# A change to a kernel

A Trainium2 kernel in raw Bass. Each change is traced through the code before it is run; then its result is given, and at the end why.

## The inputs

The reference program's inputs, by name, type and shape:

~~~text
x: float32 [16, 512, 1024]
ctx_2048: float32 [16, 512, 1024]
L0_xattn_ssm_kernel: float32 [64, 1024]
L0_xattn_D: float32 [64]
L0_ffn_router_w: float32 [1024, 32]
L0_ffn_router_bias: float32 [32]
L0_ffn_w_gate: float32 [32, 1024, 512]
L0_ffn_w_up: float32 [32, 1024, 512]
L0_ffn_w_down: float32 [32, 512, 1024]
L0_ffn_sw_gate: float32 [1024, 1024]
L0_ffn_sw_up: float32 [1024, 1024]
L0_ffn_sw_down: float32 [1024, 1024]
~~~

## The kernel

This version passes the check below. Parts that the changes do not touch are left out, as marked.

~~~python
import concourse.bass as bass
from concourse import mybir
from contextlib import ExitStack
F32 = mybir.dt.float32
F32R = mybir.dt.float32r
I32 = mybir.dt.int32
ALU = mybir.AluOpType
ACT = mybir.ActivationFunctionType
AXX = mybir.AxisListType.X
P = 128
B, CH, L = 16, 512, 1024
HD = 8
# ... lines 13 to 25 left out
NTILE = NTOK // P
EPS = 1e-5
E, EG, GSZ, TKG, K = 32, 8, 4, 4, 8
I, SI = 512, 1024
SCALE = 2.5
RB = 8
LIST = NTOK
LROWS = LIST // P
EXPERT_TILES = NTOK * K // P + E
# ... lines 35 to 37 left out
TCOLS = -(-EXPERT_TILES // P)
NE = E + SI // I
GU, DN = 4, 2
UNITS = GU + DN
SQ = 32
QUADS = P // SQ
KX, KH = L // P, I // P
C_ID, C_TRI, C_ONE = 0, 128, 256
C_GT = 384
C_EB = C_GT + EG * EG
C_TOK = C_EB + E
C_T = C_TOK + RB
C_EPS = C_T + TCOLS
C_QUAD = C_EPS + 1
C_N = C_QUAD + 1
# ... lines 53 to 71 left out
class Chain:
    def __init__(self, sem):
        self.sem, self.n = sem, 0
    def link(self, eng, ins):
        ins.then_inc(self.sem, 1)
        self.n += 1
        eng.wait_ge(self.sem, self.n)
    def restart(self, eng):
        eng.sem_clear(self.sem)
        self.n = 0
class Step:
    def __init__(self, block, u):
        self.block, self.u = block, u
    def n(self, k):
        return 8 * self.block + (self.u - k)
# ... lines 87 to 90 left out
    def on(self, k):
        return not isinstance(self.block, int) or 0 <= self.n(k) < 64
    def past(self, k):
        return self.n(k) if not isinstance(self.block, int) else min(max(self.n(k), 0), 64)
FETCH, NORM, INS, KVS, CONV, TAIL, OUT, ROUTE = -1, 0, 1, 1, 2, 3, 3, 4
LOOPED = (2, 7)
BLOCKS = 9
STEPS = 68
def walk(eng, step, chain=None):
    for block in range(LOOPED[0]):
        for u in range(8):
            step(Step(block, u))
    with eng.Fori(0, LOOPED[1] - LOOPED[0]) as turn:
        block = turn + LOOPED[0]
# ... lines 105 to 110 left out
    for block in range(LOOPED[1], BLOCKS):
        for u in range(8):
            if 8 * block + u < STEPS:
                step(Step(block, u))
def wait(eng, sem, value):
    if not isinstance(value, int) or value > 0:
# ... lines 117 to 124 stand in the diff
def load_weights(sp, raw, w_ld, gate_up, down, before_unit):
    for q in range(GU):
        before_unit(q)
        sp.dma_start(raw[:, 2 * q:2 * q + 2, :], gate_up[:, 2 * q:2 * q + 2, :]).then_inc(w_ld[q], 16)
    for q in range(DN):
        before_unit(GU + q)
        sp.dma_start(raw[:, KX + 2 * q:KX + 2 * q + 2, :], down[:, 2 * q:2 * q + 2, :])\
            .then_inc(w_ld[GU + q], 16)
def expert_weights(A, e):
    one = slice(e, e + 1) if isinstance(e, int) else bass.ds(e, 1)
    return [A[k][one].rearrange("o p k i -> (o p) k i") for k in ("w_gu", "w_dn")]
# ... lines 136 to 141 stand in the diff
    es = ExitStack()
    with es:
        def sb(name, shape, dt=F32):
            return es.enter_context(nc.sbuf_tensor(name, shape, dt))
        def sem(name):
            return es.enter_context(nc.semaphore(name))
# ... lines 148 to 162 left out
        mv_in = sb("mv_in", [P, 2])
# ... lines 164 to 170 stand in the diff
        kp_lo = klo[0][0:HEADS, 0:2, :].rearrange("p a b -> p (a b)")
        zero = osb[0][:, :, :].rearrange("p m t -> p (m t)")
        def view(t, block, at, dims):
            v = t[:, block, at:at + 1]
            return bass.AP(tensor=v.tensor, offset=v.offset, ap=[list(v.ap[0])] + dims)
        yps = [es.enter_context(nc.psum_tensor(f"yps{i}", [P, 2, 512], F32)) for i in range(2)]
        y4 = es.enter_context(nc.psum_tensor("y4", [P, LB, HALF], F32))
        ps = es.enter_context(nc.psum_tensor("ps", [P, 2 * 512], F32))
        pss = es.enter_context(nc.psum_tensor("pss", [P, 512], F32))
        setup_ld, kp_zero, kp_ready = sem("setup_ld"), sem("kp_zero"), sem("kp_ready")
        kp_high, kp_low = sem("kp_high"), sem("kp_low")
        kpad_st, lists_st = sem("kpad_st"), sem("lists_st")
# ... lines 183 to 192 left out
        y_mm, y4_mm, y_used, y4_used = sem("y_mm"), sem("y4_mm"), sem("y_used"), sem("y4_used")
# ... lines 194 to 201 stand in the diff
            sp.dma_start(xin[0][:, :], head_rows(x, 0)).then_inc(x_ld[0], 16)
            sp.dma_start(kp[:, P - 1:P - 1 + L], kern).then_inc(setup_ld, 16)
            sp.dma_start(sd_in[0:HEADS, 0:1], dvec.rearrange("(h o) -> h o", o=1)).then_inc(setup_ld, 16)
            sp.dma_start(con[:, :], A["con"]).then_inc(setup_ld, 16)
# ... lines 206 to 209 left out
            sp.dma_start(lists.rearrange("(r n) c -> r (n c)", n=P), A["blank"].to_broadcast([E * LROWS, 2 * P]))\
                .then_inc(lists_st, 16)
# ... lines 212 to 219 left out
            def step(s):
# ... lines 221 to 240 left out
                if s.on(OUT):
# ... lines 242 to 244 left out
                    sp.dma_start(xnd[bass.ds(s.n(OUT) * P, P), :], xn2[s.slot(OUT)][:, :])\
                        .then_inc(xn_st[s.slot(OUT)], 16)
            walk(sp, step)
# ... lines 248 to 254 stand in the diff
                if not s.on(KVS):
# ... lines 256 to 277 left out
            def step(s):
# ... lines 279 to 281 left out
                pair_products(s, 2)
# ... lines 283 to 288 stand in the diff
        def _(act):
            def kv_higher(s, q):
# ... lines 291 to 295 left out
                act.activation(khi[i][:, 2 * q:2 * q + 2, :], kv[q % 2][:, :, :], ACT.Copy).then_inc(kv_high, 1)
# ... lines 297 to 311 left out
            def step(s):
# ... lines 313 to 331 left out
                if s.on(OUT):
                    n = s.n(OUT)
                    act.wait_ge(out_added, n + 1)
                    wait(act, scale_out, n)
# ... lines 336 to 343 stand in the diff
                    wait(act, xn_st[s.slot(OUT)], 16 * s.half(OUT))
# ... lines 345 to 350 stand in the diff
            act.wait_ge(kpad_st, 32)
            walk(act, step)
        @block.vector
        def _(dve):
            seq = Chain(dve_seq)
            def link(ins):
                seq.link(dve, ins)
# ... lines 358 to 403 left out
            def step(s):
# ... lines 405 to 413 left out
                    scale_and_shift(sd_in, mv_in).then_inc(scale_in, 1)
# ... lines 415 to 420 stand in the diff
                    dve.wait_ge(r_ld[s.slot(OUT)], 16 * (s.half(OUT) + 1))
                    dve.wait_ge(out_mm, n + 1)
                    dve.tensor_tensor(xr[:, :], xr[:, :], ps[:, :], ALU.add).then_inc(out_added, 1)
# ... lines 424 to 426 left out
                if s.on(OUT):
# ... lines 428 to 440 stand in the diff
            dve.tensor_tensor(kp_lo, kp, kp_hi.bitcast(F32), ALU.subtract).then_inc(kp_low, 1)
            dve.wait_ge(kp_low, 1)
            dve.wait_ge(lists_st, 48)
            walk(dve, step, seq)
        @block.tensor
        def _(pe):
            def conv(s, g):
# ... lines 448 to 458 left out
                for lb in (2 * g, 2 * g + 1):
                    for d in range(lb + 1):
                        c = slice(d * P, (d + 1) * P)
                        for i, (tt, kk) in enumerate(passes):
                            last = pe.matmul(yps[g % 2][:, lb % 2, :], tt[sl][:, c], kk[sl][:, lb - d, 0:MAIN],
                                             start=(d == 0 and i == 0), stop=(d == lb and i == 2))
                last.then_inc(y_mm, 1)
            def conv_opposite(s):
# ... lines 467 to 473 left out
                for d in range(LB):
                    c = slice(d * P, (d + 1) * P)
                    for i, (tt, kk) in enumerate(passes):
                        last = pe.matmul(y4[:, d:LB, :], tt[sl][:, c], kk[sl][:, 0:LB - d, MAIN:COLS],
                                         start=(d == 0 and i == 0), stop=(d == LB - 1 and i == 2))
                last.then_inc(y4_mm, 1)
            def step(s):
                conv(s, 0)
                if s.on(INS):
# ... lines 483 to 486 left out
                    for m in range(LB):
                        last = pe.transpose(ps[:, m * P:(m + 1) * P],
# ... lines 489 to 492 left out
                if s.on(ROUTE):
# ... lines 494 to 496 left out
                    for m in range(LB):
                        last = pe.transpose(ps[:, m * P:(m + 1) * P],
                                            xn2[s.slot(ROUTE)][:, m * P:(m + 1) * P], ident)
                    last.then_inc(x2T_mm, 1)
                conv(s, 2)
                if s.on(OUT):
                    pe.wait_ge(reduced, GROUPS * (s.n(OUT) + 1))
                    wait(pe, q_copied, s.past(INS) + int(s.on(INS)))
                    wait(pe, x2T_copied, s.past(ROUTE) + int(s.on(ROUTE)))
                    for m in range(LB):
                        last = pe.transpose(ps[:, m * P:(m + 1) * P], osb[s.slot(OUT)][:, m, :], ident)
                    last.then_inc(out_mm, 1)
# ... lines 509 to 525 stand in the diff
    def routed(self, k=0):
        return self.part(k) is None
    def n(self, k=0):
        return self.first + self.u + k + 2 * self.turn
    def r(self, k=0):
        return self.n(k) - R0
    def slot(self, k=0):
        return (self.first + self.u + k) % 2
    def half(self, k=0):
        return (self.first + self.u + k) // 2 + self.turn
    def rhalf(self, k=0):
# ... lines 537 to 559 stand in the diff
    for t in range(R0 - 4, R0 + 2):
        tile(Tile(t))
    for first, end in ((R0, R1), (R1, TILES)):
# ... lines 563 to 565 left out
def feed_forward(nc, A, keep):
    xnd, acc, lists, out = A["xnd"], A["x2d"], A["lists"], A["out"]
# ... lines 568 to 570 left out
    with es:
        def sb(name, shape, dt=F32):
# ... lines 573 to 579 stand in the diff
        xg = [sb(f"xg{i}", [P, QUADS, L // QUADS]) for i in range(2)]
        xhi, xlo = sb("xhi", [P, KX, P], F32R), sb("xlo", [P, KX, P], F32R)
        hb = sb("hb", [P, I])
# ... lines 583 to 602 stand in the diff
        ex = sb("ex", [P, TCOLS])
        at = sb("at", [P, TCOLS])
        rowf = sb("rowf", [P, TCOLS])
# ... lines 606 to 610 left out
        own = [sb(f"own{i}", [P, 2], I32) for i in range(2)]
        yidx = [sb(f"yidx{i}", [P, 1], I32) for i in range(2)]
        gps = es.enter_context(nc.psum_tensor("gps", [P, 512], F32))
        ups = es.enter_context(nc.psum_tensor("ups", [P, 512], F32))
        yps = es.enter_context(nc.psum_tensor("yps", [P, 1024], F32))
# ... lines 616 to 629 stand in the diff
        own_ld = [sem(f"own_ld{i}") for i in range(2)]
        half_x_ld, x_ld = [sem(f"half_x_ld{i}") for i in range(2)], [sem(f"xg_ld{i}") for i in range(2)]
        y_st = [sem(f"y_st{i}") for i in range(2)]
        half_st, out_st = [sem(f"half_st{i}") for i in range(2)], [sem(f"out_st{i}") for i in range(2)]
        acc_ld = [sem(f"acc_ld{i}") for i in range(2)]
        pool_turns = sem("pool_turns2")
        gu_mm, down_mm = sem("gu_mm"), sem("down_mm")
        x_turned, h_turned, h_st, h_ld = sem("x_turned"), sem("h_turned"), sem("h_st"), sem("h_ld")
        silu_done, h_done = sem("silu_done"), sem("h_done")
# ... lines 639 to 646 stand in the diff
            return eng.value_load(table[0:1, bass.ds(r * FIELDS + what, 1)], min_val=0, max_val=most)
        def turn_of(eng, c, k=0):
            part = c.part(k)
# ... lines 650 to 657 left out
        def _(sp):
# ... lines 659 to 667 left out
            def store_half(n, i):
# ... lines 669 to 678 left out
            def pass_on(store, stored, first, end, ahead=0):
                with sp.Fori(0, (end - first) // 2) as turn:
                    for i in range(2):
                        n = first + 2 * turn + i
                        if ahead:
                            load_rows(n + ahead, (i + ahead) % 2)
                        store(n, i)
                        sp.wait_ge(stored[i], 16 * (first // 2 + turn + 1))
                        fetch(n + 2, i)
# ... lines 688 to 690 left out
            for i in range(2):
# ... lines 692 to 704 stand in the diff
                store_half(NTILE - 2 + i, i)
            with sp.Fori(2, NE) as e:
# ... lines 707 to 717 left out
        def _(pool):
# ... lines 719 to 752 left out
            def add_rows(c):
                i, before = c.slot(-1), c.rhalf(-1) + c.slot(-1)
# ... lines 755 to 766 left out
                pool.indirect_dma_start(out=acc, in_=yrow[i][:, :], in_offset=None,
                                        out_offset=bass.IndirectOffsetOnAxis(ap=yidx[i][:, 0:1], axis=0),
                                        compute_op=ALU.add).then_inc(y_st[i], 16)
            def tile(c):
                if c.on(3) and c.routed(3):
                    load_list(c, 3)
                if c.on(2) and c.part(2) != 0:
                    bring(c, 2)
                if c.on() and c.routed():
# ... lines 776 to 796 stand in the diff
            def split_dn(e):
                for q in range(DN):
                    act.wait_ge(w_ld[GU + q], 16 * (e + 1))
                    act.activation(whi[:, KX + 2 * q:KX + 2 * q + 2, :], raw[:, KX + 2 * q:KX + 2 * q + 2, :],
                                   ACT.Copy).then_inc(hi_dn, 1)
            def x_high(t):
                act.wait_ge(x_turned, t + 1)
                wait(act, gu_mm, t)
                act.activation(xhi[:, :, :], xt[:, :, :], ACT.Copy).then_inc(x_hi, 1)
# ... lines 806 to 815 left out
            def tile(c):
                t = c.n()
                if c.on(1):
                    x_high(c.n(1))
                if c.on():
                    act.wait_ge(gu_mm, t + 1)
                    wait(act, h_st, 16 * QUADS * t)
                    act.activation(hb[:, :], gps[:, :], ACT.Silu).then_inc(silu_done, 1)
                if c.on(1):
                    new_weights(act, c, 1, split_gu)
                if c.on():
                    spread_h(t, c.slot())
                if c.on(-1) and c.routed(-1):
                    i = c.slot(-1)
                    act.wait_ge(half_st[i], 16 * NTILE // 2)
                    act.wait_ge(own_ld[i], 16 * (c.rhalf(-1) + 1))
                    act.wait_ge(down_mm, t)
                    wait(act, y_st[i], 16 * c.rhalf(-1))
                    act.activation(yrow[i][:, 0:512], yps[:, 0:512], ACT.Copy,
                                   scale=own[i][:, 1:2].bitcast(F32)).then_inc(y_act, 1)
                if c.on():
                    collect_h(t, c.slot())
                    act.wait_ge(h_ld, 16 * (t + 1))
                    wait(act, down_mm, t)
# ... lines 840 to 849 stand in the diff
        def _(dve):
# ... lines 851 to 941 stand in the diff
                link(dve.tensor_scalar(nt[:, :], nti[:, :], 1.0, None, ALU.max))
                link(dve.tensor_tensor_scan(tend[:, :], con[:, C_ONE:C_ONE + E], nt[:, :], 0.0,
                                            ALU.mult, ALU.add))
# ... lines 945 to 953 left out
                link(dve.tensor_scalar(rowf[:, :], ex[:, :], float(LROWS), None, ALU.mult))
                dve.tensor_scalar(tab[:, :, F_EXPERT], ex[:, :], 1.0, None, ALU.add)
                dve.tensor_scalar(tab[:, :, F_FIRST], at[:, :], 0.0, None, ALU.is_equal)
# ... lines 957 to 964 stand in the diff
            def split_dn(e):
# ... lines 966 to 969 left out
            def x_turn(c, k):
                i = c.slot(k)
                if c.part(k) == 0:
                    dve.wait_ge(half_x_ld[i], 16 * QUADS * (c.half(k) + 1))
# ... lines 974 to 981 left out
            def tile(c):
                t = c.n()
                if c.on(1):
                    x_low(c.n(1))
                if c.on():
                    dve.wait_ge(silu_done, t + 1)
                    dve.tensor_tensor(hp[:, :], hb[:, :], ups[:, :], ALU.mult).then_inc(h_done, 1)
                    dve.wait_ge(h_done, t + 1)
                    dve.transpose(hb[:, :], hp[:, :]).then_inc(h_turned, 1)
                if c.on(1):
                    new_weights(dve, c, 1, split_gu)
                if c.on(2):
                    x_turn(c, 2)
                i = c.slot(-1)
                if c.on(-1) and c.routed(-1):
                    dve.wait_ge(half_st[i], 16 * NTILE // 2)
                    dve.wait_ge(own_ld[i], 16 * (c.rhalf(-1) + 1))
                    dve.wait_ge(down_mm, t)
                    wait(dve, y_st[i], 16 * c.rhalf(-1))
                    dve.tensor_scalar(yrow[i][:, 512:1024], yps[:, 512:1024], own[i][:, 1:2].bitcast(F32), None,
                                      ALU.mult).then_inc(y_dve, 1)
                elif c.on(-1):
                    part = c.part(-1)
                    dve.wait_ge(acc_ld[i], 16 * (c.half(-1) - part * (R1 - R0) // 2 + 1))
# ... lines 1006 to 1027 stand in the diff
        def _(pe):
            def three(hi, lo, chunk, outs, first, last_one):
# ... lines 1030 to 1035 left out
            def tile(c):
                t = c.n()
                if c.on():
                    e = turn_of(pe, c)
                    pe.wait_ge(x_lo, t + 1)
                    wait(pe, h_done, t)
                    for m in range(KX):
                        if m % 2 == 0:
                            pe.wait_ge(lo_gu, GU * e + m // 2 + 1)
                        last = three(xhi[:, m, :], xlo[:, m, :], m, (gps[:, :], ups[:, :]),
# ... lines 1046 to 1052 stand in the diff
                        .then_inc(rank_mm, 1)
                if c.on(-1):
                    e = turn_of(pe, c, -1)
                    pe.wait_ge(h_lo, t)
                    if c.routed(-2) and c.on(-2):
                        wait(pe, y_act, c.r(-1))
                    wait(pe, y_dve, c.n(-1))
                    for m in range(KH):
                        if m % 2 == 0:
                            pe.wait_ge(lo_dn, DN * e + m // 2 + 1)
# ... lines 1063 to 1069 stand in the diff
    A = dict(x=x, ctx=ctx, kern=kern, dvec=dvec, rw=rw, bias=bias, w_gu=w_gu, w_dn=w_dn, con=con_d,
             blank=blank, out=out)
    A["kph"] = nc.dram_tensor("kph", (HEADS, L + P), F32).ap()
    A["kpl"] = nc.dram_tensor("kpl", (HEADS, L + P), F32).ap()
    A["x2d"] = nc.dram_tensor("x2d", (NTOK + P, L), F32).ap()
    A["xnd"] = nc.dram_tensor("xnd", (NTOK + P, L), F32).ap()
    A["lists"] = nc.dram_tensor("lists", (E * LIST, 2), I32).ap()
    A["hsd"] = nc.dram_tensor("hsd", (2, P, QUADS, P), F32).ap()
    A["tabd"] = nc.dram_tensor("tabd", (TCOLS * P * FIELDS,), I32).ap()
# ... lines 1079 to 1085 stand in the diff
def blocks_of_rows(w, chunks):
    e, _, n = w.shape
    return w.reshape(e, QUADS, chunks, SQ, n).transpose(0, 1, 3, 2, 4).reshape(e, P, chunks, n)
def weights(gate, up, down, sw_gate, sw_up, sw_down):
    import numpy as np
    first, last = slice(0, I), slice(I, 2 * I)
# ... lines 1092 to 1099 left out
def kernel(**inputs):
# ... lines 1101 to 1104 left out
    con, blank = constants()
# ... lines 1106 to 1118 left out
~~~

## The check

Each version is built for the chip and then run in the instruction-level simulator with its race detector on. The run must end, and the outputs must be finite and agree with the reference within bounds. A version can fail by a data race, a semaphore race, a deadlock, NaN or inf, wrong values, a read of memory that it has not written, or a refusal by the build. The simulator fills memory that was never written with NaN and refuses most reads of bytes that still belong to an earlier tile.

## Change 1, to the kernel above

~~~diff
--- before.py
+++ after.py
@@ -117,8 +117,10 @@
         eng.wait_ge(sem, value)
 def settle(pool, turns):
     pool.sem_inc(turns, 1)
-def list_tile(pool, lists, pair, place, t, listed):
-    for k in range(K):
+SHARES = [range(0, 11), range(11, 22), range(22, 33), range(33, 44), range(44, 54), range(54, 64)]
+def list_some(pool, lists, pair, place, share, listed):
+    for n in share:
+        t, k = n // K, n % K
         pool.indirect_dma_start(
             out=lists, out_offset=bass.IndirectOffsetOnAxis(ap=place[:, t, k:k + 1], axis=0),
             in_=pair[:, t, k, :], in_offset=None).then_inc(listed, 16)
@@ -136,6 +138,105 @@
 def head_rows(t, head):
     v = t.rearrange("b (h c) l -> h c b l", c=HD)
     return v[bass.ds(head, 1)].rearrange("o c b l -> (o c) b l")
+WORK = RB // 2 * K * E + 2 * RB * E + (RB + 1) * E + 2 * RB * EG + RB * K + RB
+def routing(dve, link, chosen, wn, work, counted, keep, sems):
+    scored, chose, rank_mm, rank_used, place_free, placed = sems
+    con, biasb, sc, cnt, tokf = (keep[k] for k in ("con", "biasb", "sc", "cnt", "tokf"))
+    pair, place = keep["pair"], keep["place"]
+    at = 0
+    def part(size, pattern, **dims):
+        nonlocal at
+        at += size
+        return work[:, at - size:at].rearrange(pattern, **dims)
+    wide = part(RB // 2 * K * E, "p (t k e) -> p t k e", t=RB // 2, k=K)
+    scores = part(RB * E, "p (t e) -> p t e", e=E)
+    key = part(RB * E, "p (t e) -> p t e", e=E)
+    runs = part((RB + 1) * E, "p (t e) -> p t e", e=E)
+    gs = part(RB * EG, "p (t g) -> p t g", g=EG)
+    gsel = part(RB * EG, "p (t g) -> p t g", g=EG)
+    top = part(RB * K, "p (t k) -> p t k", k=K)
+    ws = part(RB, "p (t o) -> p t o", o=1)
+    pm = key.rearrange("p t (g c) -> p (t g) c", c=4)
+    g, gb = gs.rearrange("p t g -> p (t g)"), gsel.rearrange("p t g -> p (t g)")
+    cmp8 = wide.rearrange("p t k e -> p (t k e)").rearrange("p (s t g h) -> p s t g h", s=2, t=RB, g=EG)
+    rank, total = (counted[:, i * RB * E:(i + 1) * RB * E].rearrange("p (t e) -> p t e", e=E) for i in range(2))
+    def group_scores(r):
+        dve.wait_ge(scored, r + 1)
+        link(dve.tensor_tensor(scores, sc[:, :, :],
+                               biasb[:, :].rearrange("p (o e) -> p o e", o=1).to_broadcast([P, RB, E]), ALU.add))
+        two = scores.rearrange("p t (g a c) -> p (t g) a c", a=2, c=2)
+        dve.tensor_tensor(pm[:, :, 0:2], two[:, :, :, 0], two[:, :, :, 1], ALU.max)
+        link(dve.tensor_tensor(pm[:, :, 2:4], two[:, :, :, 0], two[:, :, :, 1], ALU.min))
+        dve.tensor_tensor(g, pm[:, :, 0], pm[:, :, 1], ALU.max)
+        dve.tensor_tensor(gb, pm[:, :, 0], pm[:, :, 1], ALU.min)
+        link(dve.tensor_tensor(pm[:, :, 2], pm[:, :, 2], pm[:, :, 3], ALU.max))
+        link(dve.tensor_tensor(gb, gb, pm[:, :, 2], ALU.max))
+        link(dve.tensor_tensor(g, g, gb, ALU.add))
+    def choose_groups(r):
+        other = gs.rearrange("p t (o g) -> p t o g", o=1).to_broadcast([P, RB, EG, EG])
+        own = gs.rearrange("p t (g o) -> p t g o", o=1).to_broadcast([P, RB, EG, EG])
+        dve.tensor_tensor(cmp8[:, 0], other, own, ALU.is_gt)
+        link(dve.tensor_tensor(cmp8[:, 1], other, own, ALU.is_equal))
+        before = con[:, C_GT:C_GT + EG * EG].rearrange("p (o g h) -> p o g h", o=1, g=EG)\
+            .to_broadcast([P, RB, EG, EG])
+        link(dve.tensor_tensor(cmp8[:, 1], cmp8[:, 1], before, ALU.mult))
+        link(dve.tensor_tensor(cmp8[:, 0], cmp8[:, 0], cmp8[:, 1], ALU.add))
+        link(dve.tensor_reduce(gsel, cmp8[:, 0], AXX, ALU.add))
+        link(dve.tensor_scalar(gsel, gsel, float(TKG), None, ALU.is_lt))
+        link(dve.tensor_tensor(scores.rearrange("p t (g c) -> p (t g) c", c=GSZ),
+                               scores.rearrange("p t (g c) -> p (t g) c", c=GSZ),
+                               gsel.rearrange("p t (g o) -> p (t g) o", o=1).to_broadcast([P, RB * EG, GSZ]),
+                               ALU.mult))
+    def choose(r):
+        link(dve.tensor_scalar(scores, scores, 0.0, None, ALU.add))
+        for t in range(RB):
+            last = dve.max(top[:, t, :], scores[:, t, :])
+        link(last)
+        for t in range(RB):
+            last = dve.match_replace(key[:, t, :], top[:, t, :], scores[:, t, :], -3e38)
+        link(last)
+        dve.tensor_tensor(chosen[:, :, :], key, scores, ALU.not_equal).then_inc(chose, 1)
+        dve.wait_ge(chose, r + 1)
+    def weigh(r):
+        link(dve.tensor_tensor(wn[:, :, :], sc[:, :, :], chosen[:, :, :], ALU.mult))
+        link(dve.tensor_reduce(ws.rearrange("p t o -> p (t o)"), wn[:, :, :], AXX, ALU.add))
+        link(dve.reciprocal(ws, ws))
+        link(dve.tensor_tensor(wn[:, :, :], wn[:, :, :], ws.to_broadcast([P, RB, E]), ALU.mult))
+        link(dve.tensor_scalar(wn[:, :, :], wn[:, :, :], SCALE, None, ALU.mult))
+    def count(r):
+        dve.wait_ge(rank_mm, r + 1)
+        link(dve.tensor_copy(runs[:, 0, :], cnt[:, :]))
+        for t in range(RB):
+            link(dve.tensor_tensor(runs[:, t + 1, :], runs[:, t, :], total[:, t, :], ALU.add))
+        dve.tensor_copy(cnt[:, :], runs[:, RB, :])
+        link(dve.tensor_tensor(key, runs[:, 0:RB, :], rank, ALU.add))
+        dve.tensor_tensor(key, key, con[:, C_EB:C_EB + E].rearrange("p (o e) -> p o e", o=1)
+                          .to_broadcast([P, RB, E]), ALU.add).then_inc(rank_used, 1)
+        dve.wait_ge(rank_used, r + 2)
+    def order(r):
+        link(dve.scalar_tensor_tensor(out=key, in0=key, scalar=1.0, in1=chosen[:, :, :], op0=ALU.add, op1=ALU.mult))
+        for t in range(RB):
+            last = dve.max(top[:, t, :], key[:, t, :])
+        link(last)
+    def match_half(h):
+        s = slice(h * RB // 2, (h + 1) * RB // 2)
+        shape = [P, RB // 2, K, E]
+        link(dve.tensor_tensor(wide, key[:, s, :].rearrange("p t (o e) -> p t o e", o=1).to_broadcast(shape),
+                               top[:, s, :].rearrange("p t (k o) -> p t k o", o=1).to_broadcast(shape),
+                               ALU.is_equal))
+        link(dve.tensor_tensor(wide, wide, wn[:, s, :].rearrange("p t (o e) -> p t o e", o=1).to_broadcast(shape),
+                               ALU.mult))
+        link(dve.tensor_reduce(pair[:, s, :, :].bitcast(F32)[:, :, :, 1], wide, AXX, ALU.add))
+    def match(r):
+        dve.wait_ge(place_free, r + 1)
+        match_half(0)
+    def hand_over(r):
+        match_half(1)
+        dve.tensor_scalar(place[:, :, :], top, -1.0, None, ALU.add)
+        link(dve.tensor_copy(pair[:, :, :, 0], tokf[:, :].rearrange("p (t o) -> p t o", o=1)
+                             .to_broadcast([P, RB, K])))
+        dve.tensor_scalar(tokf[:, :], tokf[:, :], float(QUADS * RB * P), None, ALU.add).then_inc(placed, 1)
+    return group_scores, choose_groups, choose, weigh, count, order, match, hand_over
 def mix(nc, A, keep):
     x, ctx, kern, dvec, rw, bias = A["x"], A["ctx"], A["kern"], A["dvec"], A["rw"], A["bias"]
     kph, kpl, x2d, xnd, lists = A["kph"], A["kpl"], A["x2d"], A["xnd"], A["lists"]
@@ -164,7 +265,12 @@
         sd_in = sb("sd_in", [P, 3])
         mv_out = sb("mv_out", [P, 2])
         sd_out = sb("sd_out", [P, 3])
-        lg, con, biasb = keep["lg"], keep["con"], keep["biasb"]
+        lg = sb("lg", [P, RB, E])
+        chosen = sb("chosen", [P, RB, E])
+        wn = sb("wn", [P, RB, E])
+        work = sb("work", [P, WORK])
+        con, biasb, sc, cnt, tokf = (keep[k] for k in ("con", "biasb", "sc", "cnt", "tokf"))
+        pair, place = keep["pair"], keep["place"]
         ident = con[:, C_ID:C_ID + P]
         kp = kv[0][0:HEADS, :, :].rearrange("p a b -> p (a b)")
         kp_hi = khi[0][0:HEADS, 0:2, :].rearrange("p a b -> p (a b)")
@@ -194,8 +300,10 @@
         reduced = sem("reduced")
         out_mm, out_added = sem("out_mm"), sem("out_added")
         x2T_mm, x2T_copied = sem("x2T_mm"), sem("x2T_copied")
-        lg_mm, lg_copied = sem("lg_mm"), sem("lg_copied")
-        dve_seq = sem("dve_seq")
+        lg_mm, lg_copied, scored = sem("lg_mm"), sem("lg_copied"), sem("scored")
+        chose, rank_mm, rank_used = sem("chose"), sem("rank_mm"), sem("rank_used")
+        placed, listed, place_free = sem("placed"), sem("listed"), sem("place_free")
+        dve_seq, pool_turns = sem("dve_seq"), sem("pool_turns")
         block = es.enter_context(nc.Block())
         @block.sync
         def _(sp):
@@ -248,7 +356,6 @@
             for i in range(2):
                 sp.wait_ge(x2_st[i], 16 * NTILE // 2)
                 sp.wait_ge(xn_st[i], 16 * NTILE // 2)
-            sp.wait_ge(lists_st, 48)
         @block.gpsimd
         def _(pool):
             def pair_products(s, q):
@@ -283,6 +390,21 @@
                 kv_lower(s, 1)
                 pair_products(s, 3)
                 kv_lower(s, 2)
+                for u in range(4, 8):
+                    if routes(s, u, 2):
+                        list_tokens(s.block - 2, SHARES[u - 4])
+                for u in range(2):
+                    if routes(s, u, 3):
+                        list_tokens(s.block - 3, SHARES[4 + u])
+                if routes(s, 2, 3):
+                    pool.wait_ge(listed, 16 * RB * K * (s.block - 2))
+                    pool.sem_inc(place_free, 1)
+            def list_tokens(r, share):
+                pool.wait_ge(placed, r + 1)
+                settle(pool, pool_turns)
+                list_some(pool, lists, pair, place, share, listed)
+            pool.sem_inc(place_free, 1)
+            pool.wait_ge(lists_st, 48)
             pool.wait_ge(kpad_st, 32)
             walk(pool, step)
         @block.scalar
@@ -336,8 +458,7 @@
                     statistics(xres[s.slot(OUT)], mv_out, sd_out, n, mean_out, var_out, sqrt_out)
                 if s.on(ROUTE):
                     act.wait_ge(lg_mm, s.n(ROUTE) + 1)
-                    act.activation(lg[:, bass.ds(s.n(ROUTE), 1), :].rearrange("p o e -> p (o e)"), pss[:, 0:E],
-                                   ACT.Copy)\
+                    act.activation(lg[:, (s.u - ROUTE) % RB, :], pss[:, 0:E], ACT.Copy)\
                         .then_inc(lg_copied, 1)
                 if s.on(OUT):
                     act.wait_ge(scale_out, s.n(OUT) + 1)
@@ -345,6 +466,9 @@
                     wait(act, x2T_mm, s.n(OUT) - 1)
                     act.activation(xn2[s.slot(OUT)][:, :], xres[s.slot(OUT)][:, :], ACT.Identity,
                                    bias=sd_out[:, 2:3], scale=sd_out[:, 1:2]).then_inc(normed2, 1)
+                if routes(s, 3, 1):
+                    act.wait_ge(lg_copied, s.n(ROUTE) + 1)
+                    act.activation(sc[:, :, :], lg[:, :, :], ACT.Sigmoid).then_inc(scored, 1)
             act.wait_ge(kp_ready, 1)
             act.activation(kp_hi, kp, ACT.Copy).then_inc(kp_high, 1)
             act.wait_ge(setup_ld, 80)
@@ -415,6 +539,12 @@
                 times_queries(s, CONV, 1)
                 opposite_pairs(s, CONV, 0)
                 sum_terms(s, CONV, 0)
+                for u in range(4, 8):
+                    if routes(s, u, 1):
+                        route[u - 4](s.block - 1)
+                for u in range(4):
+                    if routes(s, u, 2):
+                        route[u + 4](s.block - 2)
                 times_queries(s, CONV, 2)
                 if s.on(OUT):
                     n, xr = s.n(OUT), xres[s.slot(OUT)]
@@ -428,13 +558,18 @@
                     dve.wait_ge(sqrt_out, n + 1)
                     wait(dve, normed2, n)
                     scale_and_shift(sd_out, mv_out).then_inc(scale_out, 1)
+            route = routing(dve, link, chosen, wn, work, pss[:, 0:2 * RB * E], keep,
+                            (scored, chose, rank_mm, rank_used, place_free, placed))
+            dve.sem_inc(rank_used, 1)
             dve.memset(kp[:, 0:P - 1], 0.0).then_inc(kp_zero, 1)
             dve.memset(zero, 0.0).then_inc(kp_zero, 1)
             for to in prod:
                 v = view(to, 0, 3 * PLANE + 1, [[SLOTS, 2], [2, 2 * P]])
                 dve.memset(v, 0.0)
             dve.memset(kp[:, P - 1 + L:P + L], 0.0)
+            dve.memset(cnt[:, :], 0.0)
             dve.wait_ge(setup_ld, 80)
+            link(dve.tensor_copy(tokf[:, :], con[:, C_TOK:C_TOK + RB]))
             dve.tensor_tensor(kp[:, P - 1:P], kp[:, P - 1:P], sd_in[0:HEADS, 0:1], ALU.add)\
                 .then_inc(kp_ready, 1)
             dve.wait_ge(kp_high, 1)
@@ -509,17 +644,29 @@
                 if s.on(ROUTE):
                     pe.wait_ge(x2T_copied, s.n(ROUTE) + 1)
                     wait(pe, lg_copied, s.past(ROUTE))
+                    wait(pe, rank_used, s.block)
                     for m in range(LB):
                         last = pe.matmul(pss[:, 0:E], x2T[:, m, :], rws[:, m, :],
                                          start=(m == 0), stop=(m == LB - 1))
                     last.then_inc(lg_mm, 1)
                 conv(s, 3)
+                if routes(s, 7, 1):
+                    ranks(s, s.block - 1)
+            def ranks(s, r):
+                pe.wait_ge(chose, r + 1)
+                wait(pe, lg_copied, s.past(ROUTE) + int(s.on(ROUTE)))
+                m = chosen[:, :, :].rearrange("p t e -> p (t e)")
+                pe.matmul(pss[:, 0:RB * E], con[:, C_TRI:C_TRI + P], m, start=True, stop=True)
+                pe.matmul(pss[:, RB * E:2 * RB * E], con[:, C_ONE:C_ONE + P], m, start=True, stop=True)\
+                    .then_inc(rank_mm, 1)
             pe.wait_ge(setup_ld, 80)
             walk(pe, step)
+def routes(s, u, since=2):
+    return s.u == u and (not isinstance(s.block, int) or since <= s.block)
 class Tile:
-    def __init__(self, first, u=0, turn=0, rnd=None, piece=None):
+    def __init__(self, first, u=0, turn=0, piece=None):
         self.first, self.u, self.turn, self.fixed = first, u, turn, isinstance(turn, int)
-        self.rnd, self.piece = rnd, piece
+        self.piece = piece
     def part(self, k=0):
         t = self.first + self.u + k
         return 0 if t < R0 else None if t < R1 else 1
@@ -537,23 +684,17 @@
         return self.half(k) - R0 // 2
     def on(self, k=0):
         return not self.fixed or 0 <= self.n(k) < TILES
-ROUNDS, PIECES, RANKS = NTILE // RB, 6, 2
-PLANNED = 2 + ROUNDS * PIECES
+LAST, PIECES, RANKS = NTILE // RB - 1, 8, 3
+PLANNED = 2 + PIECES
 def pairs(eng, tile, first, end):
     with eng.Fori(0, (end - first) // 2) as turn:
         for u in range(2):
             tile(Tile(first, u, turn))
-def walk_routing(eng, tile, chain=None):
+def walk_first(eng, tile):
     for t in range(2):
         tile(Tile(t))
-    with eng.Fori(0, ROUNDS) as rnd:
-        if chain:
-            chain.restart(eng)
-        for u in range(PIECES):
-            tile(Tile(2, u, rnd * (PIECES // 2), rnd, u))
-    if chain:
-        chain.restart(eng)
-    tile(Tile(PLANNED, piece=PIECES))
+    for u in range(PIECES + 1):
+        tile(Tile(2 + u, piece=u))
     tile(Tile(PLANNED + 1))
     pairs(eng, tile, PLANNED + 2, R0 - 4)
 def walk_rest(eng, tile):
@@ -573,7 +714,7 @@
             return es.enter_context(nc.sbuf_tensor(name, shape, dt))
         def sem(name):
             return es.enter_context(nc.semaphore(name))
-        con, biasb, lg = keep["con"], keep["biasb"], keep["lg"]
+        con, cnt, pair, place = (keep[k] for k in ("con", "cnt", "pair", "place"))
         whi = sb("whi", [P, KX + KH, 2 * I], F32R)
         wlo = sb("wlo", [P, KX + KH, 2 * I], F32R)
         raw = sb("raw", [P, KX + KH, 2 * I])
@@ -583,20 +724,9 @@
         hz = sb("hz", [P, QUADS, KH, SQ])
         hhi, hlo = sb("hhi", [P, KH, P], F32R), sb("hlo", [P, KH, P], F32R)
         yrow = [sb(f"yrow{i}", [P, L]) for i in range(2)]
-        wide = sb("wide", [P, RB // 2, K, E])
-        scores = sb("scores", [P, RB, E])
-        chosen = sb("chosen", [P, RB, E])
-        wn = sb("wn", [P, RB, E])
-        key = sb("key", [P, RB, E])
-        runs = sb("runs", [P, RB + 1, E])
-        gs = sb("gs", [P, RB, EG])
-        gsel = sb("gsel", [P, RB, EG])
-        top = sb("top", [P, RB, K])
-        ws = sb("ws", [P, RB])
-        tokf = sb("tokf", [P, RB])
-        cnt = sb("cnt", [P, E])
-        pair = sb("pair", [P, RB, K, 2], I32)
-        place = sb("place", [P, RB, K], I32)
+        chosen = sb("last_chosen", [P, RB, E])
+        wn = sb("last_wn", [P, RB, E])
+        work = sb("last_work", [P, WORK])
         nti = sb("nti", [P, E], I32)
         nt = sb("nt", [P, E])
         tend = sb("tend", [P, E])
@@ -616,14 +746,8 @@
         xt = es.enter_context(nc.psum_tensor("xt", [P, KX, P], F32))
         hp = es.enter_context(nc.psum_tensor("hp", [P, I], F32))
         pss = es.enter_context(nc.psum_tensor("counts", [P, 512], F32))
-        msk, rep = scores, key
-        pm = key[:, :, :].rearrange("p t (g c) -> p (t g) c", c=4)
-        cmp8 = wide[:, :, :, :].rearrange("p t k e -> p (t k e)")\
-            .rearrange("p (s t g h) -> p s t g h", s=2, t=RB, g=EG)
-        past = wide[:, 0, :, :].rearrange("p k e -> p (k e)")[:, 0:TCOLS * (E - 1)]\
-            .rearrange("p (c e) -> p c e", e=E - 1)
-        pastn = wide[:, 1, :, :].rearrange("p k e -> p (k e)")[:, 0:TCOLS * (E - 1)]\
-            .rearrange("p (c e) -> p c e", e=E - 1)
+        past, pastn = (work[:, i * TCOLS * (E - 1):(i + 1) * TCOLS * (E - 1)]
+                       .rearrange("p (c e) -> p c e", e=E - 1) for i in range(2))
         hi_gu, lo_gu, hi_dn, lo_dn = sem("hi_gu"), sem("lo_gu"), sem("hi_dn"), sem("lo_dn")
         quad_ready, xidx_ready, yidx_ready = sem("quad_ready"), sem("xidx_ready"), sem("yidx_ready")
         idx_ld = [sem(f"idx_ld{i}") for i in range(2)]
@@ -639,8 +763,9 @@
         x_hi, x_lo, h_hi, h_lo = sem("x_hi"), sem("x_lo"), sem("h_hi"), sem("h_lo")
         y_act, y_dve = sem("y_act"), sem("y_dve")
         w_ld = [sem(f"w_ld{q}") for q in range(UNITS)]
-        scored, chose, rank_mm = sem("scored"), sem("chose"), sem("rank_mm")
-        placed, listed, place_free = sem("placed"), sem("listed"), sem("place_free")
+        scored, chose, rank_mm = sem("last_scored"), sem("last_chose"), sem("last_rank_mm")
+        rank_used, placed, place_free = sem("last_rank_used"), sem("last_placed"), sem("last_place_free")
+        listed = [sem(f"listed{r}") for r in range(2)]
         tab_ready, tab_st, tab_ld, route_seq = sem("tab_ready"), sem("tab_st"), sem("tab_ld"), sem("route_seq")
         block = es.enter_context(nc.Block())
         def entry(eng, r, what, most):
@@ -692,13 +817,13 @@
                 fetch(i, i)
             load_rows(2, 0)
             load_weights(sp, raw, w_ld, *expert_weights(A, 1), before_unit(1))
-            pass_on(store_half, half_st, 0, PLANNED + 2, 3)
+            pass_on(store_half, half_st, 0, PLANNED + 4, 3)
             sp.wait_ge(tab_ready, 1)
             sp.dma_start(A["tabd"].rearrange("(c p k) -> p c k", p=P, k=FIELDS), tab[:, :, :]).then_inc(tab_st, 16)
             sp.wait_ge(tab_st, 16)
             sp.dma_start(table[:, :], A["tabd"][0:EXPERT_TILES * FIELDS].rearrange("(o n) -> o n", o=1))\
                 .then_inc(tab_ld, 16)
-            pass_on(store_half, half_st, PLANNED + 2, NTILE - 4, 3)
+            pass_on(store_half, half_st, PLANNED + 4, NTILE - 4, 3)
             load_rows(NTILE - 1, 1)
             pass_on(store_half, half_st, NTILE - 4, NTILE - 2)
             for i in range(2):
@@ -776,21 +901,25 @@
                     load_own(c)
                 if c.on(-1) and c.routed(-1):
                     add_rows(c)
+            for n in range(0, RB * K, 4):
+                pool.wait_ge(x_turned, 2 + n // 4)
+                settle(pool, pool_turns)
+                list_some(pool, lists, pair, place, range(n, n + 4), listed[0])
+            pool.wait_ge(listed[0], 16 * RB * K)
             pool.sem_inc(place_free, 1)
-            with pool.Fori(0, ROUNDS) as rnd:
-                pool.wait_ge(placed, rnd + 1)
+            pool.wait_ge(placed, 1)
+            for n in range(0, RB * K, 4):
+                pool.wait_ge(x_turned, 2 + RB * K // 4 + n // 4)
                 settle(pool, pool_turns)
-                for t in range(RB):
-                    list_tile(pool, lists, pair, place, t, listed)
-                pool.wait_ge(listed, 16 * RB * K * (rnd + 1))
-                pool.sem_inc(place_free, 1)
+                list_some(pool, lists, pair, place, range(n, n + 4), listed[1])
+            pool.wait_ge(listed[1], 16 * RB * K)
             pool.wait_ge(quad_ready, 1)
             pool.wait_ge(tab_ld, 16)
             walk_rest(pool, tile)
         @block.scalar
         def _(act):
-            def split_gu(e):
-                for q in range(GU):
+            def split_gu(e, units=range(GU)):
+                for q in units:
                     act.wait_ge(w_ld[q], 16 * (e + 1))
                     act.activation(whi[:, 2 * q:2 * q + 2, :], raw[:, 2 * q:2 * q + 2, :], ACT.Copy)\
                         .then_inc(hi_gu, 1)
@@ -840,10 +969,10 @@
                     act.activation(hhi[:, :, :].rearrange("p k (q s) -> p q k s", s=SQ), hz[:, :, :, :], ACT.Copy)\
                         .then_inc(h_hi, 1)
                     new_weights(act, c, 0, lambda e: (wait(act, down_mm, t), split_dn(e)))
-            split_gu(0)
+            split_gu(0, range(1))
             x_high(0)
-            act.activation(lg[:, :, :], lg[:, :, :], ACT.Sigmoid).then_inc(scored, 1)
-            walk_routing(act, tile)
+            split_gu(0, range(1, GU))
+            walk_first(act, tile)
             act.wait_ge(tab_ld, 16)
             walk_rest(act, tile)
         @block.vector
@@ -851,91 +980,8 @@
             seq = Chain(route_seq)
             def link(ins):
                 seq.link(dve, ins)
-            def choose_groups(r):
-                dve.wait_ge(scored, 1)
-                link(dve.tensor_tensor(scores[:, :, :], lg[:, bass.ds(r * RB, RB), :],
-                                       biasb[:, :].rearrange("p (o e) -> p o e", o=1).to_broadcast([P, RB, E]), ALU.add))
-                two = scores[:, :, :].rearrange("p t (g a c) -> p (t g) a c", a=2, c=2)
-                dve.tensor_tensor(pm[:, :, 0:2], two[:, :, :, 0], two[:, :, :, 1], ALU.max)
-                link(dve.tensor_tensor(pm[:, :, 2:4], two[:, :, :, 0], two[:, :, :, 1], ALU.min))
-                g = gs[:, :, :].rearrange("p t g -> p (t g)")
-                gb = gsel[:, :, :].rearrange("p t g -> p (t g)")
-                dve.tensor_tensor(g, pm[:, :, 0], pm[:, :, 1], ALU.max)
-                dve.tensor_tensor(gb, pm[:, :, 0], pm[:, :, 1], ALU.min)
-                link(dve.tensor_tensor(pm[:, :, 2], pm[:, :, 2], pm[:, :, 3], ALU.max))
-                link(dve.tensor_tensor(gb, gb, pm[:, :, 2], ALU.max))
-                link(dve.tensor_tensor(g, g, gb, ALU.add))
-                other = gs[:, :, :].rearrange("p t (o g) -> p t o g", o=1).to_broadcast([P, RB, EG, EG])
-                own = gs[:, :, :].rearrange("p t (g o) -> p t g o", o=1).to_broadcast([P, RB, EG, EG])
-                dve.tensor_tensor(cmp8[:, 0], other, own, ALU.is_gt)
-                link(dve.tensor_tensor(cmp8[:, 1], other, own, ALU.is_equal))
-                before = con[:, C_GT:C_GT + EG * EG].rearrange("p (o g h) -> p o g h", o=1, g=EG)\
-                    .to_broadcast([P, RB, EG, EG])
-                link(dve.tensor_tensor(cmp8[:, 1], cmp8[:, 1], before, ALU.mult))
-                link(dve.tensor_tensor(cmp8[:, 0], cmp8[:, 0], cmp8[:, 1], ALU.add))
-                link(dve.tensor_reduce(gsel[:, :, :], cmp8[:, 0], AXX, ALU.add))
-                link(dve.tensor_scalar(gsel[:, :, :], gsel[:, :, :], float(TKG), None, ALU.is_lt))
-                link(dve.tensor_tensor(msk[:, :, :].rearrange("p t (g c) -> p (t g) c", c=GSZ),
-                                       scores[:, :, :].rearrange("p t (g c) -> p (t g) c", c=GSZ),
-                                       gsel[:, :, :].rearrange("p t (g o) -> p (t g) o", o=1)
-                                       .to_broadcast([P, RB * EG, GSZ]), ALU.mult))
-            def choose(r):
-                link(dve.tensor_scalar(msk[:, :, :], msk[:, :, :], 0.0, None, ALU.add))
-                for t in range(RB):
-                    last = dve.max(top[:, t, :], msk[:, t, :])
-                link(last)
-                for t in range(RB):
-                    last = dve.match_replace(rep[:, t, :], top[:, t, :], msk[:, t, :], -3e38)
-                link(last)
-                dve.tensor_tensor(chosen[:, :, :], rep[:, :, :], msk[:, :, :], ALU.not_equal)\
-                    .then_inc(chose, 1)
-                dve.wait_ge(chose, r + 1)
-            def weigh(r):
-                link(dve.tensor_tensor(wn[:, :, :], lg[:, bass.ds(r * RB, RB), :], chosen[:, :, :], ALU.mult))
-                link(dve.tensor_reduce(ws[:, :], wn[:, :, :], AXX, ALU.add))
-                link(dve.reciprocal(ws[:, :], ws[:, :]))
-                link(dve.tensor_tensor(wn[:, :, :], wn[:, :, :],
-                                       ws[:, :].rearrange("p (t o) -> p t o", o=1).to_broadcast([P, RB, E]),
-                                       ALU.mult))
-                link(dve.tensor_scalar(wn[:, :, :], wn[:, :, :], SCALE, None, ALU.mult))
-            def count(r):
-                dve.wait_ge(rank_mm, r + 1)
-                total = pss[:, RB * E:2 * RB * E].rearrange("p (t e) -> p t e", e=E)
-                link(dve.tensor_copy(runs[:, 0, :], cnt[:, :]))
-                for t in range(RB):
-                    link(dve.tensor_tensor(runs[:, t + 1, :], runs[:, t, :], total[:, t, :], ALU.add))
-                dve.tensor_copy(cnt[:, :], runs[:, RB, :])
-                link(dve.tensor_tensor(key[:, :, :], runs[:, 0:RB, :],
-                                       pss[:, 0:RB * E].rearrange("p (t e) -> p t e", e=E), ALU.add))
-                link(dve.tensor_tensor(key[:, :, :], key[:, :, :],
-                                       con[:, C_EB:C_EB + E].rearrange("p (o e) -> p o e", o=1)
-                                       .to_broadcast([P, RB, E]), ALU.add))
-            def assign(r):
-                link(dve.scalar_tensor_tensor(out=key[:, :, :], in0=key[:, :, :], scalar=1.0,
-                                              in1=chosen[:, :, :], op0=ALU.add, op1=ALU.mult))
-                for t in range(RB):
-                    last = dve.max(top[:, t, :], key[:, t, :])
-                link(last)
-                dve.wait_ge(place_free, r + 1)
-                match_half(0)
-            def match_half(h):
-                s = slice(h * RB // 2, (h + 1) * RB // 2)
-                shape = [P, RB // 2, K, E]
-                link(dve.tensor_tensor(wide[:, :, :, :],
-                                       key[:, s, :].rearrange("p t (o e) -> p t o e", o=1).to_broadcast(shape),
-                                       top[:, s, :].rearrange("p t (k o) -> p t k o", o=1).to_broadcast(shape),
-                                       ALU.is_equal))
-                link(dve.tensor_tensor(wide[:, :, :, :], wide[:, :, :, :],
-                                       wn[:, s, :].rearrange("p t (o e) -> p t o e", o=1).to_broadcast(shape),
-                                       ALU.mult))
-                link(dve.tensor_reduce(pair[:, s, :, :].bitcast(F32)[:, :, :, 1], wide[:, :, :, :], AXX, ALU.add))
-            def hand_over(r):
-                match_half(1)
-                dve.tensor_scalar(place[:, :, :], top[:, :, :], -1.0, None, ALU.add)
-                link(dve.tensor_copy(pair[:, :, :, 0], tokf[:, :].rearrange("p (t o) -> p t o", o=1)
-                                     .to_broadcast([P, RB, K])))
-                dve.tensor_scalar(tokf[:, :], tokf[:, :], float(QUADS * RB * P), None, ALU.add)\
-                    .then_inc(placed, 1)
+            route = routing(dve, link, chosen, wn, work, pss[:, 0:2 * RB * E], keep,
+                            (scored, chose, rank_mm, rank_used, place_free, placed))
             def plan_tiles(r):
                 link(dve.tensor_scalar(nti[:, :], cnt[:, :], float(P - 1), None, ALU.add))
                 link(dve.tensor_scalar(nti[:, :], nti[:, :], P.bit_length() - 1, None, ALU.logical_shift_right))
@@ -957,8 +1003,8 @@
                 dve.tensor_tensor(tab[:, :, F_ROW], rowf[:, :], at[:, :], ALU.add).then_inc(tab_ready, 1)
             def low(dst, src, hi):
                 return dve.tensor_tensor(dst, src, hi.bitcast(F32), ALU.subtract)
-            def split_gu(e):
-                for q in range(GU):
+            def split_gu(e, units=range(GU)):
+                for q in units:
                     r = slice(2 * q, 2 * q + 2)
                     dve.wait_ge(hi_gu, GU * e + q + 1)
                     low(wlo[:, r, :], raw[:, r, :], whi[:, r, :]).then_inc(lo_gu, 1)
@@ -1006,22 +1052,23 @@
                     dve.wait_ge(down_mm, t)
                     dve.tensor_tensor(yrow[i][:, :], yrow[i][:, :], yps[:, :], ALU.add).then_inc(y_dve, 1)
                 if c.piece is not None:
-                    (choose_groups, choose, weigh, count, assign, hand_over, plan_tiles)[c.piece](c.rnd)
+                    (route + (plan_tiles,))[c.piece](0)
                 if c.on():
                     dve.wait_ge(h_hi, t + 1)
                     low(hlo[:, :, :].rearrange("p k (q s) -> p q k s", s=SQ), hz[:, :, :, :],
                         hhi[:, :, :].rearrange("p k (q s) -> p q k s", s=SQ)).then_inc(h_lo, 1)
                     new_weights(dve, c, 0, split_dn)
             x_turn(Tile(0), 0)
-            split_gu(0)
+            split_gu(0, range(1))
             x_low(0)
+            split_gu(0, range(1, GU))
             x_turn(Tile(0), 1)
             for q in range(QUADS):
                 last = dve.tensor_copy(quad[:, q:q + 1], con[:, C_QUAD:C_QUAD + 1])
             last.then_inc(quad_ready, 1)
-            dve.memset(cnt[:, :], 0.0)
-            dve.tensor_copy(tokf[:, :], con[:, C_TOK:C_TOK + RB])
-            walk_routing(dve, tile, seq)
+            dve.sem_inc(scored, 1)
+            dve.sem_inc(rank_used, 1)
+            walk_first(dve, tile)
             dve.wait_ge(tab_ld, 16)
             walk_rest(dve, tile)
         @block.tensor
@@ -1046,7 +1093,7 @@
                                      m == 0, m == KX - 1)
                     last.then_inc(gu_mm, 1)
                 if c.piece == RANKS:
-                    pe.wait_ge(chose, c.rnd + 1)
+                    pe.wait_ge(chose, 1)
                     m = chosen[:, :, :].rearrange("p t e -> p (t e)")
                     pe.matmul(pss[:, 0:RB * E], con[:, C_TRI:C_TRI + P], m, start=True, stop=True)
                     pe.matmul(pss[:, RB * E:2 * RB * E], con[:, C_ONE:C_ONE + P], m, start=True, stop=True)\
@@ -1063,7 +1110,7 @@
                         last = three(hhi[:, m, :], hlo[:, m, :], KX + m,
                                      (yps[:, 0:512], yps[:, 512:1024]), m == 0, m == KH - 1)
                     last.then_inc(down_mm, 1)
-            walk_routing(pe, tile)
+            walk_first(pe, tile)
             pe.wait_ge(tab_ld, 16)
             walk_rest(pe, tile)
 def program(nc, x, ctx, kern, dvec, rw, bias, w_gu, w_dn, con_d, blank, out):
@@ -1079,7 +1126,9 @@
     with ExitStack() as es:
         def sb(name, shape, dt=F32):
             return es.enter_context(nc.sbuf_tensor(name, shape, dt))
-        keep = dict(lg=sb("lg", [P, NTILE, E]), con=sb("con", [P, C_N]), biasb=sb("biasb", [P, E]))
+        keep = dict(con=sb("con", [P, C_N]), biasb=sb("biasb", [P, E]), sc=sb("sc", [P, RB, E]),
+                    cnt=sb("cnt", [P, E]), tokf=sb("tokf", [P, RB]),
+                    pair=sb("pair", [P, RB, K, 2], I32), place=sb("place", [P, RB, K], I32))
         mix(nc, A, keep)
         feed_forward(nc, A, keep)
 _INS = ["x", "ctx", "L0_xattn_ssm_kernel", "L0_xattn_D", "L0_ffn_router_w", "L0_ffn_router_bias"]
~~~

### Trace

1. Hunks in order.
   - `list_tile` becomes `list_some`, driven by `SHARES`: 64 entries in six shares, 11+11+11+11+10+10.
   - New `routing(...)` builds views on one `work` buffer and returns eight stages.
   - `mix` SBUF: local `lg`, `chosen`, `wn`, `work`. `sc`, `cnt`, `tokf`, `pair`, `place` come from `keep`.
   - `mix` semaphores: `scored`, `chose`, `rank_mm`, `rank_used`, `placed`, `listed`, `place_free`, `pool_turns`.
   - SP loses its `lists_st` wait; Pool gains one.
   - Pool gains listing, ACT a rotating `lg` and a Sigmoid, DVE the stages, PE `ranks` into `pss`. `routes` is new.
   - `feed_forward`: routing of one last round over tiles 2 to 10, two listing rounds paced by `x_turned`, split `split_gu(0)`, store loop break at `PLANNED + 4`.
   - `program`: `keep` is rebuilt.

2. `work` size. `WORK` is 1024 + 512 + 288 + 128 + 64 + 8 = 2024 floats. The parts are wide 1024, scores 256, key 256, runs 288, gs 64, gsel 64, top 64, ws 8, also 2024. `cmp8` needs 2·8·8·8 = 1024 and fits `wide`. `past` and `pastn` need 2·5·31 = 310. This closes. `mix` grows by about 4.8 KiB net, but its total cannot be formed from the printed lines.

3. ACT and `lg`. ROUTE is 4, so `n = 8*block + u - 4`. Row `(s.u - ROUTE) % RB` is 0 at u=4 and 7 at u=3 of the next block. At block b, u=3, the Sigmoid sees round b−1 complete, after `act.wait_ge(lg_copied, s.n(ROUTE) + 1)`. Can it overwrite `sc` while `weigh` of the previous round reads it? That `weigh` ran at u=7 one block earlier, and ACT has since passed `act.wait_ge(scale_out, ...)`, raised by a later DVE step. At block 8, u=3, OUT is off, but step (8,2) with n=63 made that wait. Closed.

4. PE and bank `pss`. `ranks` fills all 512 columns at u=7 of block b. May the next `pe.matmul(pss[:, 0:E], ...)` overwrite unread counts? It waits `rank_used >= s.block`. The initial increment gives 1, and `count(r)` brings it to r+2. At block b, `count(b-2)` gives exactly b. DVE reaches `count` after products of `conv(s, 1)`, which PE issues before this wait, so no cycle shows. The two `start=True` matmuls share a bank; per the Trainium skill's PSUM page `first_mm` clears bits, not data, and neither product accumulates later. Closed.

5. DVE stages in `mix`. At u=4..7 of block b come `group_scores` to `weigh` for r=b−1; at u=0..3 come `count` to `hand_over` for r=b−2. `chosen` is rewritten at u=6, after `count` waited `rank_mm` for the previous round. Rounds 0 to 6 finish here, the last `hand_over(6)` at (8,3). Round 7 is left to `feed_forward`, with `sc` ready. Closed.

6. Pool listing in `mix`. The first `hand_over(0)` runs at block 2, u=3. Shares 0..3 of round r go at block r+2, u=4..7, and shares 4, 5 at block r+3, u=0, 1. The tail is guarded by `routes(s, u, 3)`. Does that guard hold at block 2?
   - `routes` returns `s.u == u and (not isinstance(s.block, int) or since <= s.block)`.
   - `LOOPED = (2, 7)`, so block 2 is the first trip of `with eng.Fori(0, LOOPED[1] - LOOPED[0]) as turn`, with `block = turn + LOOPED[0]`. `block` is not an int there, and `since` is ignored.
   - Thus on turn 0, u=0, Pool emits `list_tokens(s.block - 3, SHARES[4])` with r = −1.

7. Following that trip. `pool.wait_ge(placed, r + 1)` becomes `placed >= 0` and passes. `list_some` then takes n = 44..53: t=5, k=4 through t=6, k=5. Each indirect DMA takes its row from `place[:, t, k:k + 1]` and its data from `pair[:, t, k, :]`. Who wrote these? `place` is written only in `hand_over`, first at block 2, u=3. `pair` is written first by `match(0)` at block 2, u=2, which covers only t=0..3 through `match_half(0)`; t=4..7 follow in `hand_over`. The printed setup clears `cnt`, copies `tokf` and clears `kp` parts, but never `pair` or `place`, and neither buffer existed in `mix` before. Could Pool be late enough to find them written? Even then nothing would make `hand_over` wait for the completion of n=44..63. Pool's u=0 listing comes two steps before `hand_over(0)`, and Pool also feeds the convolution steps, so it is expected to run first. The rows used as scatter indices are unwritten memory, and NaN bit patterns read as int32 are not valid rows of `lists` (32·8192 rows).

8. Further effects of that trip. At u=2 `pool.wait_ge(listed, 16 * RB * K * (s.block - 2))` waits for 0, and `place_free` becomes 2 one round too early. `match(1)` at block 3 could then write `pair` while round 0 is still being listed. The stray 20 DMAs add 320 to `listed`, so later round waits can be met by the wrong increments. `match(0)` itself can also race with the stray reads. These are secondary.

9. `feed_forward` listing. Pool loops `for n in range(0, RB * K, 4)` with `pool.wait_ge(x_turned, 2 + n // 4)`, from 2 to 17, and only then raises `last_place_free`. DVE runs piece 6, `match`, at tile 8, waiting `place_free >= 1`. By then `x_turn` has handled tiles 0..10. The increment itself is in lines left out, but `act.wait_ge(x_turned, t + 1)` before reading all of `xt` implies one per tile, hence 11. Pool stops at n=40, needing 12, and DVE stops at `match`. Nothing else raises that semaphore, so this looks like a deadlock, though later than step 7.

10. Remaining places. Pieces 0..8 map to tiles 2..10, `RANKS = 3` puts the PE matmuls after `choose` at tile 4 and before `count` at tile 6, and `plan_tiles` runs at tile 10. The store loop break at 14 is even. `split_gu` units keep their increment order: unit 0, then 1..3. These close.

11. Ranking. The stray listing in the first looped block is met in `mix`, well before the `feed_forward` cycle. It sends scatter indices from a `place` that no instruction has yet written. A race report on the same bytes is the nearest alternative, and the later deadlock comes behind it. The forecast is a failure on an unwritten read or out-of-bounds index.

Verdict before the run: it reads memory that it has not written, or goes out of bounds (chance of passing: 3 in 100).

### Result

The version read memory that it had not written, or went out of bounds.

~~~text
RuntimeError: Attempt to read data for sbuf tensor place (id: 12) accessed memory that's uninitialized
~~~

## Trying a fix

Step 7 found it: `place` in the message is the scatter index, read at turn 0 for r = -1 because `since = 3` is ignored for a looped block. Blocks below every `since` must be unrolled. Step 9's cycle, 11 turns against 12, needs a slower threshold as well.

~~~diff
--- before.py
+++ after.py
@@ -94,5 +94,5 @@
         return self.n(k) if not isinstance(self.block, int) else min(max(self.n(k), 0), 64)
 FETCH, NORM, INS, KVS, CONV, TAIL, OUT, ROUTE = -1, 0, 1, 1, 2, 3, 3, 4
-LOOPED = (2, 7)
+LOOPED = (3, 7)
 BLOCKS = 9
 STEPS = 68
@@ -903,5 +903,5 @@
                     add_rows(c)
             for n in range(0, RB * K, 4):
-                pool.wait_ge(x_turned, 2 + n // 4)
+                pool.wait_ge(x_turned, 2 + n // 8)
                 settle(pool, pool_turns)
                 list_some(pool, lists, pair, place, range(n, n + 4), listed[0])
~~~

Block 2 becomes an int, so its tail listing and early `place_free` vanish; looped blocks start at 3, where every guard holds. The first listing in `feed_forward` then needs at most 9 turns, below the likely 11 before `match`. The risks are a left-out line tied to the old loop start, a longer unreset chain over three blocks, and a race that the first stop hid. These weigh less than the closed faults. Chance of passing: 77 in 100.

The patched version passed the check.

The run confirms that the patched version passes; it was not run on a chip. `LOOPED = (3, 7)` cures the fault, giving up one loop turn for an unrolled block.

"Blocks below every `since`" is too narrow: unrolling must cover those below the largest, 3. No run tested either line of the patch alone, so the pass does not show that `2 + n // 8` was needed; the 11 turns behind it and the unreset chain rest on left-out lines. The new threshold gives up the pacing of four entries per turn, now eight.

## Why change 1 failed

In `routes`, `not isinstance(s.block, int) or since <= s.block` lets a symbolic block past any `since`, so the loop's first block must satisfy each guard. Before the change all listing stood in `feed_forward` behind `pool.wait_ge(placed, rnd + 1)`, which asks for at least 1. A chip would be harmed too (not run): leftover bytes would serve as destination rows in `lists`, and the Trainium skill's hang page names an invalid DMA address as a cause of aborts.

The trace in hindsight. The forecast was right. Step 6 decided it, by seeing that `since` is ignored inside `Fori`; step 7 carried it to the unwritten `place`.

Step 7 is false in one number: "two steps before `hand_over(0)`". From u=0 to u=3 is three steps.

Step 8 is false where it says that `match(0)` can race with the stray reads. Those reads are n = 44 to 63, which is t = 5 to 7, while `match(0)` runs only `match_half(0)` and writes `pair` for t = 0 to 3. The stage that writes the bytes they read is `hand_over(0)`.

Step 9's second fault rests on the left-out `x_turned` increment, and no run showed it: the failing run stopped before it, and the patched version no longer has the wait in that form. By the printed lines its arithmetic holds at one increment per tile.

The result settles the doubt in step 7 whether Pool could come late enough: in the simulator it did not.

To carry over. When a stage guard lets every non-int block through, evaluate it on the first looped trip: each `since` must be no greater than the loop's first block, or, as here, a wait on round −1 becomes a wait for 0.
